# On-chip hand-over of the transposed activations to the FFN, a separate staging buffer for the first query tiles, and a re-spread of the weight-combination jobs

A Trainium2 kernel in raw Bass, reviewed for correctness before it was run.

## The reference

~~~python
import numpy as np
import jax
import jax.numpy as jnp
def _softmax(x, axis=-1):
    return jax.nn.softmax(x, axis=axis)
def _gelu(x):
    return jax.nn.gelu(x, approximate=True)
def _silu(x):
    return jax.nn.silu(x)
def _sigmoid(x):
    return jax.nn.sigmoid(x)
def _layernorm(x, axis=-1, eps=1e-05):
    m = jnp.mean(x, axis=axis, keepdims=True)
    v = jnp.var(x, axis=axis, keepdims=True)
    return (x - m) / jnp.sqrt(v + eps)
def _scatter_add(tgt, idx, src, axis=0):
    return tgt.at[idx].add(src)
def _segment_sum(src, seg, n):
    return jax.ops.segment_sum(src, seg, n)
kernel_name = 'mk_seq_preln_d1_jaxref_r4_d938a2'
def setup_inputs(seed: int=0):
    np.random.seed(seed)
    _w = jnp.asarray
    def _L0_attn_setup():
        import jax, jax.numpy as jnp
        import numpy as np
        H = 1024
        D = H // 4
        key = jax.random.key(seed)
        k1, k2, k3, k4, k5 = jax.random.split(key, 5)
        x = jax.random.normal(k1, (4, 1024, H), dtype=jnp.float32)
        s_in = 1.0 / np.sqrt(H)
        Wqkv = jax.random.normal(k2, (H, 3 * D), dtype=jnp.float32) * s_in
        bqkv = jax.random.normal(k3, (3 * D,), dtype=jnp.float32) * 0.01
        Wo = jax.random.normal(k4, (D, H), dtype=jnp.float32) * (1.0 / np.sqrt(D))
        bo = jax.random.normal(k5, (H,), dtype=jnp.float32) * 0.01
        return {'x': x, 'Wqkv': Wqkv, 'bqkv': bqkv, 'Wo': Wo, 'bo': bo}
    _L0_attn_in = _L0_attn_setup()
    def _L0_ffn_setup():
        import jax, jax.numpy as jnp
        import numpy as np
        HID, INT, LAT, NE, K = (1024, 2048, 512, 8, 2)
        LN_EPS = 1e-05
        def _layernorm(x, gamma, beta):
            mu = jnp.mean(x, axis=-1, keepdims=True)
            var = jnp.var(x, axis=-1, keepdims=True)
            return (x - mu) * jax.lax.rsqrt(var + LN_EPS) * gamma + beta
        key = jax.random.key(seed)
        ks = jax.random.split(key, 8)
        s = lambda d: 1.0 / np.sqrt(d)
        return {'hidden_states': jax.random.normal(ks[0], (4, 512, HID), jnp.float32), 'gate_w': jax.random.normal(ks[1], (HID, NE), jnp.float32) * s(HID), 'up_w': jax.random.normal(ks[2], (HID, INT), jnp.float32) * s(HID), 'down_w': jax.random.normal(ks[3], (INT, HID), jnp.float32) * s(INT), 'fc1_w': jax.random.normal(ks[4], (HID, LAT), jnp.float32) * s(HID), 'fc2_w': jax.random.normal(ks[5], (LAT, HID), jnp.float32) * s(LAT), 'expert_w': jax.random.normal(ks[6], (LAT, LAT), jnp.float32), 'ln_gamma': jnp.ones((HID,), jnp.float32), 'ln_beta': jnp.zeros((HID,), jnp.float32)}
    _L0_ffn_in = _L0_ffn_setup()
    _d = {'L0_attn_x': _L0_attn_in['x'], 'L0_attn_Wqkv': _L0_attn_in['Wqkv'], 'L0_attn_bqkv': _L0_attn_in['bqkv'], 'L0_attn_Wo': _L0_attn_in['Wo'], 'L0_attn_bo': _L0_attn_in['bo'], 'L0_ffn_gate_w': _L0_ffn_in['gate_w'], 'L0_ffn_up_w': _L0_ffn_in['up_w'], 'L0_ffn_down_w': _L0_ffn_in['down_w'], 'L0_ffn_fc1_w': _L0_ffn_in['fc1_w'], 'L0_ffn_fc2_w': _L0_ffn_in['fc2_w'], 'L0_ffn_expert_w': _L0_ffn_in['expert_w'], 'L0_ffn_ln_gamma': _L0_ffn_in['ln_gamma'], 'L0_ffn_ln_beta': _L0_ffn_in['ln_beta']}
    _x0 = _d['L0_attn_x']
    _d['L0_attn_x'] = jax.random.normal(jax.random.fold_in(jax.random.key(seed), 1), (2, 2048, 1024), dtype=_x0.dtype)
    del _x0
    return _d
def reference(L0_attn_x, L0_attn_Wqkv, L0_attn_bqkv, L0_attn_Wo, L0_attn_bo, L0_ffn_gate_w, L0_ffn_up_w, L0_ffn_down_w, L0_ffn_fc1_w, L0_ffn_fc2_w, L0_ffn_expert_w, L0_ffn_ln_gamma, L0_ffn_ln_beta):
    def _L0_attn_ref(x, Wqkv, bqkv, Wo, bo):
        import jax, jax.numpy as jnp
        import numpy as np
        H = 1024
        D = H // 4
        B, S, C = x.shape
        d = C // 4
        qkv = jnp.einsum('bsc,cf->bsf', x, Wqkv) + bqkv
        qkv = qkv.reshape(B, S, 3, d)
        q, k, v = (qkv[:, :, 0], qkv[:, :, 1], qkv[:, :, 2])
        scale = 1.0 / jnp.sqrt(jnp.float32(d)).astype(x.dtype)
        attn = jnp.einsum('bqd,bkd->bqk', q, k) * scale
        attn = jax.nn.softmax(attn, axis=-1)
        out = jnp.einsum('bqk,bkd->bqd', attn, v)
        return jnp.einsum('bqd,dc->bqc', out, Wo) + bo
    def _L0_ffn_ref(hidden_states, gate_w, up_w, down_w, fc1_w, fc2_w, expert_w, ln_gamma, ln_beta):
        import jax, jax.numpy as jnp
        import numpy as np
        HID, INT, LAT, NE, K = (1024, 2048, 512, 8, 2)
        LN_EPS = 1e-05
        def _layernorm(x, gamma, beta):
            mu = jnp.mean(x, axis=-1, keepdims=True)
            var = jnp.var(x, axis=-1, keepdims=True)
            return (x - mu) * jax.lax.rsqrt(var + LN_EPS) * gamma + beta
        logits = jnp.einsum('bsh,he->bse', hidden_states, gate_w)
        routing_weights, selected_experts = jax.lax.top_k(logits, K)
        h = jax.nn.relu(jnp.einsum('bsh,hi->bsi', hidden_states, up_w)) ** 2
        shared_out = jnp.einsum('bsi,ih->bsh', h, down_w)
        x_latent = jnp.einsum('bsh,hl->bsl', hidden_states, fc1_w)
        expert_out = jnp.einsum('bsl,lm->bsm', x_latent, expert_w)
        moe_out = expert_out * jnp.sum(routing_weights, axis=-1, keepdims=True)
        routed_out = jnp.einsum('bsl,lh->bsh', moe_out, fc2_w)
        return _layernorm(shared_out + routed_out, ln_gamma, ln_beta)
    x = L0_attn_x
    x = x + _L0_attn_ref(_layernorm(x, axis=-1), L0_attn_Wqkv, L0_attn_bqkv, L0_attn_Wo, L0_attn_bo)
    x = x + _L0_ffn_ref(_layernorm(x, axis=-1), L0_ffn_gate_w, L0_ffn_up_w, L0_ffn_down_w, L0_ffn_fc1_w, L0_ffn_fc2_w, L0_ffn_expert_w, L0_ffn_ln_gamma, L0_ffn_ln_beta)
    return x
_drawn_inputs = setup_inputs
def setup_inputs(seed=0):
    import zlib
    import numpy as np
    out = dict(_drawn_inputs(seed))
    spreads = {'L0_ffn_ln_gamma': (1.0, 0.2), 'L0_ffn_ln_beta': (0.0, 0.1)}
    factors = {'L0_attn_bqkv': 4.043, 'L0_attn_bo': 5.323}
    for name, (base, spread) in spreads.items():
        noise = np.random.default_rng([zlib.crc32(name.encode()), seed]).standard_normal(out[name].shape)
        drawn = base * np.exp(spread * noise) if base else spread * noise
        out[name] = jnp.asarray(drawn.astype(out[name].dtype))
    for name, factor in factors.items():
        out[name] = (out[name] * factor).astype(out[name].dtype)
    return out
~~~

## The kernel before

This version passed the check below.

Parts that the change does not touch are left out, as marked.

~~~python
from contextlib import ExitStack
import numpy as np
import concourse.bass as bass
from concourse import mybir
from concourse.alu_op_type import AluOpType as ALU
F32 = mybir.dt.float32
F32R = mybir.dt.float32r
AF = mybir.ActivationFunctionType
AX = mybir.AxisListType.X
EPS = 1e-5
KB = 1024
BASE = 1152
class Queue:
    def __init__(self, sem):
        self.sem, self.count, self.ops, self.known = sem, 0, [], {}
    def wait(self, *toks):
        for sem, val in toks:
            if self.known.get(sem.name, 0) < val:
                self.known[sem.name] = val
                self.ops.append(lambda e, s=sem, v=val: e.wait_ge(s, v))
    def put(self, fn, *toks, sig=True):
        self.wait(*toks)
# ... lines 23 to 34 left out
def transformer_layer(nc, x, wqk, wv, bqk, bv, wo, woT, bo, boc, gate, upfc, dn, expT, fc2, gamma, beta, out):
    ctx = ExitStack()
    sem = lambda name: ctx.enter_context(nc.semaphore(name))
    slab = ctx.enter_context(nc.sbuf_tensor("slab", [128, 229344 - BASE], mybir.dt.uint8))
    psum = ctx.enter_context(nc.psum_tensor("psum", [128, 4096], F32))
# ... lines 40 to 49 left out
    def dma(dst, src, sl, *toks, q=None):
        s = slot(sl)
        s.n += 16
        (q or sp).wait(*toks)
        (q or sp).ops.append(lambda e: e.dma_start(dst, src).then_inc(s.sem, 16))
        return (s.sem, s.n)
    def A(o, i, f, *toks, **kw):
# ... lines 57 to 77 left out
    qk_s = nc.dram_tensor("qk_s", (8, 4, 128, 512), F32).ap()
    v_s = nc.dram_tensor("v_s", (4096, 264), F32).ap()
    att_s = nc.dram_tensor("att_s", (4096, 1032), F32).ap()
    x1b_s = nc.dram_tensor("x1b_s", (4096, 1024), F32).ap()
    e2_s = nc.dram_tensor("e2_s", (2, 4, 128, 512), F32).ap()
    wu_s = nc.dram_tensor("wu_s", (7, 10, 128, 1024), F32).ap()
    wd_s = nc.dram_tensor("wd_s", (7, 10, 128, 1024), F32).ap()
    xT_s = nc.dram_tensor("xT_s", (8, 4, 128, 1024), F32).ap()
# ... lines 86 to 106 left out
    GR = small("GR", [128, 8, 8])
    mv1 = small("mv1", [128, 32, 2])
    SG = small("SG", [128, 2, 8])
    GX = small("GX", [128, 8])
# ... lines 111 to 126 left out
    def rstd(mv, ve, r, tm, a, b, *toks):
        V, R, T = ve[:, a:b], r[:, a:b], tm[:, a:b]
# ... lines 129 to 134 left out
    ETH, ETL = (at(n, [128, 4, 512], F32R, o) for n, o in (("ETH", 0), ("ETL", 8)))
# ... lines 136 to 138 left out
    ETR = at("ETR", [128, 4, 512], F32, 192.5)
    WQH, WQL = (at(n, [128, 4, 8, 128], F32R, o) for n, o in (("WQH", 64), ("WQL", 80)))
    WVH, WVL = (at(n, [128, 8, 264], F32R, o) for n, o in (("WVH", 96), ("WVL", 104.25)))
    WQR = at("WQR", [128, 4, 8, 128], F32, 144.5)
    WVR = at("WVR", [128, 8, 256], F32, 160.5)
    XA = [(at(f"XA{i}h", [128, 8, 512], F32R, 112.5 + 32 * i), at(f"XA{i}l", [128, 8, 512], F32R, 128.5 + 32 * i))
          for i in range(2)]
    RAW = [at(f"RAW{i}", [128, 4, 1024], F32, 176.5 + 16 * i) for i in range(2)]
    OUT = at("OUT", [128, 3, 512], F32, 208.5)
    bvb = at("bvb", [128, 264], F32, 214.5)
    STG = at("STG", [128, 2, 512], F32, 215.75)
    KH, KL = (at(n, [128, 2, 2048], F32R, o) for n, o in (("KH", 0), ("KL", 16)))
    VH, VL = (at(n, [128, 16, 256], F32R, o) for n, o in (("VH", 32), ("VL", 48)))
    QA = [(at(f"Q{i}h", [128, 2, 512], F32R, 112.5 + 8 * i), at(f"Q{i}l", [128, 2, 512], F32R, 116.5 + 8 * i))
          for i in range(2)]
    SA = at("SA", [128, 10, 1024], F32, 64)
    mx = at("mx", [128, 1024], F32, 176.6875)
    MB = at("MB", [128, 512], F32, 180.6875)
    ld_x = {}
    def load_x(t, tt, *toks):
        ld_x[t, tt] = dma(RAW[t % 2][:, tt, :], x[rows(t, tt)], f"raw{t % 2}{tt}", *toks)
    ld_e, ld_f = {}, {}
    def load_e(mt):
# ... lines 162 to 180 left out
    t_bv0 = dve.put(lambda e: e.memset(bvb[:, 256:264], 0.0))
    ld_bv = dma(bvb[:, 0:256], bv.rearrange("(a n) -> a n", a=1).to_broadcast([128, 256]), "bv")
    ld_wq = [dma(WQR[:, i], wqk[i], f"wq{i}") for i in range(4)]
    ld_wv = dma(WVR[:, :, :], wv, "wv")
    def split(h, lo, src, *toks):
        a = A(h, src, AF.Copy, *toks)
        hi_tok[0] = a
# ... lines 188 to 347 left out
    def pe_v(t, tt):
        h, lo = XA[t % 2]
        o = bank(v_bank(t, tt), 264)
        if t == 7:
            free = (ev_v[6, 2], ev_v[6, 3]) if tt < 2 else (xt_ev[7, 2],)
        elif tt < 2:
            free = (ev_v[t - 1, tt] if t else xt_ev[0, 3],)
        else:
            free = (xt_ev[t + 1, 3],)
        for k in range(8):
            xs = slice(128 * tt, 128 * tt + 128)
            mm(o, h[:, k, xs], WVH[:, k, :], k == 0, False, wsp[4], xs1[t, 3], *free)
            mm(o, h[:, k, xs], WVL[:, k, :], False, False)
            t_pv[t, tt] = mm(o, lo[:, k, xs], WVH[:, k, :], False, k == 7, sig=(k == 7))
    def ev_v_f(t, tt):
        s = out_slot(t)
        ev_v[t, tt] = TT(outs[s][:, 0:264], bank(v_bank(t, tt), 264), bvb[:, :], ALU.add, t_pv[t, tt], ld_bv, t_bv0, *out_tok.get(s, ()))
        out_at[t, 4 + tt] = s
    def st_v_f(t, tt):
        s = out_at[t, 4 + tt]
        st_v[t, tt] = dma(v_s[512 * t + 128 * tt:512 * t + 128 * tt + 128], outs[s][:, 0:264], f"out{s}", ev_v[t, tt], q=act)
        out_tok[s] = (st_v[t, tt],)
    kv_sp = {}
    stg = {"n": 0, "free": {}, "bufs": [STG[:, 0, :], STG[:, 1, :]], "pre": "stg"}
    def kv_load(b, what, k):
        s = stg["n"] % 2
        stg["n"] += 1
        stg[b, what, k] = s
        blk, half = 4 * b + k // 2, k % 2
        if what == "k":
            src = qk_s[blk, 2:4, :, 256 * half:256 * half + 256].rearrange("d p n -> p d n")
            toks = (st_qk[blk, 2], st_qk[blk, 3])
        else:
            src = v_s[2048 * b + 256 * k:2048 * b + 256 * k + 256, 0:256].rearrange("(t p) n -> p t n", t=2)
            toks = (st_v[blk, 2 * half], st_v[blk, 2 * half + 1])
        kv_ld[b, what, k] = dma(stg["bufs"][s].rearrange("p (a n) -> p a n", a=2), src, f"{stg['pre']}{s}", *toks,
                                *stg["free"].get(s, out_tok[3 + s]))
    def kv_split(b, what, k, *free):
        s = stg[b, what, k]
        if what == "k":
            h, lo = KH[:, :, 256 * k:256 * k + 256], KL[:, :, 256 * k:256 * k + 256]
        else:
            h, lo = VH[:, 2 * k:2 * k + 2, :], VL[:, 2 * k:2 * k + 2, :]
        b2 = stg["bufs"][s].rearrange("p (a n) -> p a n", a=2)
        kv_sp[b, what, k] = split(h, lo, b2, kv_ld[b, what, k], *free)
        stg["free"][s] = (kv_sp[b, what, k],)
    kv_ld = {}
    q_sp, q_ld = {}, {}
    def q_load_a(i, d):
        s = d
        q_ld[i, d] = dma(stg["bufs"][s], qk_s[i, d], f"{stg['pre']}{s}", st_qk[i, d], *stg["free"].get(s, ()))
    def q_split_a(i, d):
        q_sp[i] = split(QA[i % 2][0][:, d, :], QA[i % 2][1][:, d, :], stg["bufs"][d], q_ld[i, d], t_pv[6, 3])
        stg["free"][d] = (q_sp[i],)
    S_pe, S_ev, mx_t, ch = {}, {}, {}, {}
    MB_t, mxf = {}, {}
    def pe_S(i, k, *toks0, cs=(0, 1)):
        h, lo = QA[i % 2]
        b = i // 4
        for c in cs:
            kt, bk = 2 * k + c, 2 * (k % 2) + c
            toks = [kv_sp[b, "k", k], q_sp[i], *toks0]
            if 8 * i + k >= 2:
                toks.append(S_ev[divmod(8 * i + k - 2, 8)])
            if i > 0 and k == 1:
                toks.append(MB_t[i - 1])
            for d in range(2):
                ks = slice(128 * kt, 128 * kt + 128)
                mm(bank(bk), KH[:, d, ks], h[:, d, :], d == 0, False, *toks)
                mm(bank(bk), KH[:, d, ks], lo[:, d, :], False, False)
                last = c == 1 and d == 1
                S_pe[i, k] = mm(bank(bk), KL[:, d, ks], h[:, d, :], False, d == 1, sig=last)
    def sa(i, k):
        return (8 * i + k) % 10
    sa_free = {}
    def ev_S(i, k):
        s = sa(i, k)
        S_ev[i, k] = A(SA[:, s, :], psum[:, 1024 * (k % 2):1024 * (k % 2) + 1024], AF.Copy, S_pe[i, k], *sa_free.get(s, ()))
    def mx_op(i, k):
        s = SA[:, sa(i, k), :]
        if k == 1:
            mx_t[i, k] = TT(mx[:, :], SA[:, sa(i, 0), :], s, ALU.max, S_ev[i, 0], S_ev[i, 1], *(() if i else quad_st["qd"]))
        elif k > 1:
            mx_t[i, k] = TT(mx[:, :], mx[:, :], s, ALU.max, S_ev[i, k], mx_t[i, k - 1])
    def m_fold(i):
# ... lines 433 to 439 left out
    def m_bc(i, *free):
        for j in range(4):
            o, s = bank(3)[:, 128 * j:128 * j + 128], m4[:, j:j + 1].to_broadcast([128, 128])
            t = pe.put(lambda e, o=o, s=s: e.transpose(o, s, idn[:, :]), m4_t[i], sig=(j == 3))
        MB_t[i] = A(MB[:, :], bank(3), AF.Copy, t, *free)
    sub_t, exp_t, ph_t, pl_t, acc_t, pv_t = {}, {}, {}, {}, {}, {}
    def P_sub(i, k):
        s = SA[:, sa(i, k), :].rearrange("p (c n) -> p c n", c=2)
        mb = MB[:, :].rearrange("p (o n) -> p o n", o=1).to_broadcast([128, 2, 512])
        sub_t[i, k] = TT(s, s, mb, ALU.subtract, MB_t[i], S_ev[i, k])
    def P_exp(i, k):
        s = SA[:, sa(i, k), :]
        exp_t[i, k] = A(s, s, AF.Exp, sub_t[i, k], scale=1.0 / 16.0)
    U_AT = {1: 0, 2: 1, 4: 2, 5: 3, 6: 4, 7: 5, 3: 6}
    D_AT = {1: 0, 2: 1, 3: 2, 5: 3, 6: 4, 7: 5, 4: 6}
# ... lines 455 to 518 left out
    QB = [(at(f"QR{i}a", [128, 8, 512], F32, o), at(f"QH{i}a", [128, 7, 512], F32R, o + 16), at(f"QE{i}a", [128, 1, 512], F32, o + 30))
          for i, o in enumerate((0, 32))]
    QD, QE = ((at(f"QR{n}", [128, 8, 256], F32, o), at(f"QH{n}", [128, 7, 256], F32R, o + 8), None)
              for n, o in (("d", 176.5), ("e", 128.5)))
    QC = (at("QRc", [128, 8, 256], F32, 204.71875), at("QHc", [128, 7, 256], F32R, 212.71875), None)
# ... lines 524 to 526 left out
    for m, (kind, j) in enumerate(jobs):
        def run(kind=kind, j=j, b=m % 2, g0=4 + 11 * m // 2):
            for g, task in zip((0, 3, 4, 5, 5, 6, 7), quad_tasks(kind, j, *QB[b], f"q{b}", 512, 0, *quad_st.get(f"q{b}", t_e2all))):
                if g:
                    plan.add(g0 + g, task)
                else:
                    task()
        plan.add(4 + 11 * m // 2, run)
    for t in range(8):
# ... lines 536 to 550 left out
    for u in range(2, 8):
        b = 12 * (u - 1)
        for tt in range(4):
            if u > 2:
                plan.add(b - 13, lambda u=u, tt=tt: load_x(u, tt, xt_pe[u - 2, 3]))
            plan.add(b - 9 + tt, ln_stats, u, tt)
        plan.add(b - 6, ln_rstd, u, 0, 4)
        for tt in range(4):
            plan.add(b - 3 + tt // 2, ln_norm, u, tt)
        for a in range(4):
            plan.add(b + 2 * a, xt_tr, u, a)
            plan.add(b + 2 * a, lambda u=u, a=a, n=b + 2 * a + 1: plan.at.setdefault(n, []).insert(0, xt_evac(u, a)))
    for m, (buf, name, steps) in enumerate((
            (QD, "qd", (68, 70, 71, 72, 72, 72, 73)), (QD, "qd", (74, 76, 77, 78, 78, 78, 79)),
            (QD, "qd", (80, 82, 83, 84, 84, 84, 85)), (QD, "qd", (86, 87, 88, 89, 89, 89, 90)),
            (QE, "qe", (84, 86, 87, 88, 88, 88, 89)), (QE, "qe", (90, 91, "S0", "S1", "S1", "S1", "S2")),
            (QE, "qe", ("S3", "S4", "S5", "S6", "S6", "S6", "S7")))):
        def run(m=m, buf=buf, name=name, steps=steps):
            free = quad_st.get(name, (xt_pe[6, 3],) if name == "qd" else (t_pv[6, 3],))
            tasks = quad_tasks("d", 1 + m // 2, *buf, name, 256, m % 2, *free)
            tasks[0]()
            for n, task in zip(steps[1:], tasks[1:]):
                plan.add(n, task)
        plan.add(steps[0], run)
    for j, w in enumerate("kv"):
        for k in range(8):
            n = (67, 76)[j] + k
            plan.add(n, kv_load, 0, w, k)
            plan.add(n + 2, lambda w=w, k=k, j=j: kv_split(0, w, k, *quad_st[f"q{j}"]))
    for j in range(4):
        plan.add((84, 85, 88, 89)[j], q_load_a, j // 2, j % 2)
        plan.add((86, 87, 90, 91)[j], q_split_a, j // 2, j % 2)
    for g in range(96):
        t, n = divmod(g, 12)
        if g == 92:
            for k in range(8):
                pe_S(0, k, ev_qk[7, 2], ev_qk[7, 3], ev_v[6, 0], ev_v[6, 1])
                ev_S(0, k)
                mx_op(0, k)
                plan.run(f"S{k}")
            m_fold(0)
# ... lines 592 to 604 left out
    plan.run(96)
    t_A = t_pv[7, 3]
    PP = [(at(f"PH{i}", [128, 2, 512], F32R, o), at(f"PL{i}", [128, 2, 512], F32R, o + 4)) for i, o in enumerate((128.5, 136.5, 104))]
    WOH, WOL = (at(n, [128, 2, 1032], F32R, o) for n, o in (("WOH", 144.5), ("WOL", 152.5625)))
    WOR = at("WOR", [128, 2, 1024], F32, 160.625)
    WOT = at("WOT", [128, 8, 256], F32, 168.625)
    OH, OL = (at(n, [128, 2, 512], F32R, o) for n, o in (("OH", 160.625), ("OL", 164.625)))
    ATT = at("ATT", [128, 2, 1032], F32, 168.625)
    acc = at("acc", [128, 1024], F32, 182.6875)
    QR = at("QR", [128, 2, 512], F32, 186.6875)
    KVR = at("KVR", [128, 2, 512], F32, 190.6875)
    LA = at("LA", [128, 1032], F32, 190.6875)
    BO = at("BO", [128, 1024], F32, 194.71875)
    LX = at("LX", [128, 1024], F32, 198.71875)
    gred, boc_s = at("gred", [128, 2, 8], F32, 200.71875), at("boc_s", [128, 8], F32, 200.875)
    GW, WGS = at("GW", [128, 8, 8], F32, 198.71875), at("WGS", [8, 256], F32, 199.71875)
    T2 = at("T2", [128, 4, 8, 4, 32], F32, 204.71875)
    stg = {"n": 0, "free": {n: (xt_pe[7, 3], *quad_st["qd"]) for n in range(2)}, "bufs": [KVR[:, 0, :], KVR[:, 1, :]], "pre": "kvr"}
    ld_bo = [dma(BO[:, :], bo.rearrange("(a n) -> a n", a=1).to_broadcast([128, 1024]), "bo", xt_pe[7, 3])]
    ld_wo = dma(WOR[:, :, :], wo, "wo", t_A)
    wo_sp = {}
    def wo_split(d):
        wo_sp[d] = split(WOH[:, d, 0:1024], WOL[:, d, 0:1024], WOR[:, d, :], ld_wo)
    ld_boc = dma(boc_s[:, :], boc, "boc", xt_pe[7, 3])
    ld_wot = dma(WOT[:, :, :], woT, "wot", t_A)
    wg = {}
    def gate_sums():
        ge = GR[:, :, :].rearrange("p k e -> p e k")
        bc = boc_s[:, :].rearrange("p (k o) -> p k o", o=1).to_broadcast([128, 8, 8])
        a = TT(GW[:, :, :], GR[:, :, :], bc, ALU.mult, ld_g, ld_boc, xt_pe[7, 3])
        dve.put(lambda e: e.tensor_reduce(gred[:, 0, :], ge, axis=AX, op=ALU.add))
        wg["a"] = dve.put(lambda e: e.tensor_reduce(gred[:, 1, :], GW[:, :, :].rearrange("p k e -> p e k"), axis=AX, op=ALU.add), a)
    def gate_sums2():
        k = mm(bank(7, 16), one[:, :].to_broadcast([128, 128]), gred[:, :, :].rearrange("p a e -> p (a e)"), True, True,
               wg["a"], t_one, ev_v[7, 3], sig=True)
        wg["sg"] = CP(SG[:, :, :].rearrange("p a e -> p (a e)"), bank(7, 16), k)
    def wo_gate1():
        for k in range(8):
            t = mm(bank(6)[0:8, 0:256], GR[:, k, :], WOT[:, k, :], k == 0, k == 7, ld_g, ld_wot, ev_v[7, 2], sig=(k == 7))
        wg[0] = A(WGS[:, :], bank(6)[0:8, 0:256], AF.Copy, t, xt_pe[7, 3])
    def wo_gate2():
        for d in range(2):
            o, i = bank(6)[:, 256 + 8 * d:264 + 8 * d], WGS[:, 128 * d:128 * d + 128]
            t = pe.put(lambda e, o=o, i=i: e.transpose(o, i, idn[0:8, 0:8]), wg[0], sig=(d == 1))
        src = bank(6)[:, 256:272].rearrange("p (d e) -> p d e", d=2)
        wo_sp[1] = wg[1] = split(WOH[:, :, 1024:1032], WOL[:, :, 1024:1032], src, t)
    def q_load(i):
        q_ld[i] = dma(QR[:, :, :], qk_s[i, 0:2].rearrange("d p n -> p d n"), "qr", st_qk[i, 0], st_qk[i, 1],
                      *((q_sp[i - 1],) if i > 2 else (xt_pe[7, 3], *quad_st["qd"])))
    def q_split(i):
        q_sp[i] = split(QA[i % 2][0][:, :, :], QA[i % 2][1][:, :, :], QR[:, :, :], q_ld[i], S_pe[i - 2, 7])
    def pslot(i, k):
        return PP[(8 * i + k) % 3]
    def pfree(i, k):
        n = 8 * i + k - 3
        return (pv_t[n // 8, n % 8],) if n >= 0 else (t_A, *quad_st["qe"])
    def P_h(i, k):
        s = SA[:, sa(i, k), :].rearrange("p (c n) -> p c n", c=2)
# ... lines 663 to 748 left out
    def ln2_tasks(t, tt, LX, LA, BO, T2, bet, p, lx_free=(), la_free=(), t2_free=()):
# ... lines 750 to 758 left out
        def add1():
            s["k"] = TT(LX[:, :], LX[:, :], BO[:, :], ALU.add, s["x"], ld_bo[-1])
        def add2():
            s["k"] = TT(LX[:, :], LX[:, :], LA[:, 0:1024], ALU.add, s["k"], s["a"])
            if bet is None:
                s["b"] = dma(LA[:, 0:1024], beta.rearrange("(a n) -> a n", a=1).to_broadcast([128, 1024]), f"la{LX.name}", s["k"])
        def st1():
            bn(LX[:, 0:512], st[:, tt, 0:6], s["k"])
            s["st"] = bn(LX[:, 512:1024], st[:, tt, 6:12])
        def st2():
            k = aggr(mvA[:, tt, :], st[:, tt, :], s["st"], *((gl_t[t - 1, tt],) if t else ()))
            s["r"] = rstd(mvA, veA, rA, tA, tt, tt + 1, k, dev_t[0], *((ln2_tr[t - 1, tt],) if t else ()))
        def gate():
            k = TS(ga[:, :], GX[:, :], mv1[:, 4 * t + tt, 1:2], None, ALU.mult, ALU.bypass, s["g"], q=pool)
# ... lines 773 to 790 left out
        def store():
            x1b_st[t, tt] = dma(x1b_s[rows(t, tt)], LA[:, 0:1024], f"la{LX.name}", s["w"], q=act)
        def norm():
            s["n"] = TS(LX[:, :], LX[:, :], mvA[:, tt, 0:1], rA[:, tt:tt + 1], ALU.subtract, ALU.mult, s["r"])
        def trans():
            ln2_tr[t, tt] = dve.put(lambda e: e.transpose(
                T2[:, :, :, tt, :].rearrange("p m k r -> p k m r"), LX[:, :].rearrange("p (k m c) -> p k m c", k=8, m=4)), s["n"], *(t2_free() if callable(t2_free) else t2_free),
                *((xt_st[t - 1],) if t else ()))
        def xt(g):
            if tt == 3:
                src = T2[32 * g:32 * g + 32].rearrange("p m k t r -> p m (k t r)")
                xt_st[t] = dma(xT_s[t, g].rearrange("(m c) n -> c m n", m=4), src, "xt", ln2_tr[t, 3])
        return [load, gload, add1, add2, st1, st2, gate, addb, norm, trans, top2, store, *(lambda g=g: xt(g) for g in range(4))]
    def ln2_at(plan, c, at_, *args, **free):
        for n, task in zip(at_, ln2_tasks(*args, **free)):
            if n:
                plan.add(c + n, task)
            else:
                task()
    def P_exph(i, k):
        P_exp(i, k)
# ... lines 812 to 815 left out
    XS = [(at(f"XS{i}h", [128, 4, 512], F32R, 16 * i), at(f"XS{i}l", [128, 4, 512], F32R, 16 * i + 8),
           at(f"XS{i}r", [128, 4, 512], F32, 16 * i + 8)) for i in range(4)]
    RG = [[(at(f"RG{i}{h}h", [128, 2, 512], F32R, 16 * i + 8 * h), at(f"RG{i}{h}l", [128, 2, 512], F32R, 16 * i + 8 * h + 4),
            at(f"RG{i}{h}r", [128, 2, 512], F32, 16 * i + 8 * h + 4)) for h in range(2)] for i in range(4)]
    HB = [at(f"HB{i}", [128, 5, 2, 512], F32, o) for i, o in enumerate((64, 88, 128, 148))]
    WR = [at(f"WR{n}", [128, 2, 512], F32R, o) for n, o in enumerate((112, 116, 120, 124, 84, 108))]
    XT = [at(f"XT{i}", [128, 4, 8, 4, 32], F32, 16 * i) for i in range(4)]
    M_LX, M_LA, BETA, GAMMA = (at(n, [128, w], F32, o) for n, w, o in (
        ("M_LX", 1024, 168), ("M_LA", 1032, 172), ("BETA", 1024, 180.0625), ("GAMMA", 1024, 184.0625)))
    XL = [(at(f"XLX{i}", [128, 1024], F32, 16 * i), at(f"XLA{i}", [128, 1032], F32, 16 * i + 4),
           at(f"XBO{i}", [128, 1024], F32, 16 * i + 8.0625)) for i in range(4)]
    SB = at("SB", [128, 2, 512], F32, 176.0625)
    RES = [at(f"RES{i}", [128, 2, 512], F32, o) for i, o in enumerate((168, 172, 0, 4, 8, 12, 16, 20))]
    ZR = [at("ZR0", [128, 2, 4, 512], F32, 188.125), at("ZR1", [128, 2, 4, 512], F32, 204.125)]
    def chain(i, k):
        return (ph_t[i, k], pl_t[i, k], acc_t[i, k])
    def quarters(s):
        a, b, c, d = 0, 1, 2, 3
        for _ in range(s):
            a, b, c, d = b, d, c, a
        return HB[a], HB[b], HB[c], HB[d]
    def x_raw(s, name):
        if name in ("B11", "B21") and s == 0:
            return XS[0 if name == "B11" else 1][2][:, :, :]
        c, d = quarters(s)[2:]
        to, half = {"B11": (d, 0), "T1": (d, 0), "B21": (d, 1), "T4": (d, 1), "B12": (c, 0), "T3": (c, 0), "B22": (c, 1)}[name]
        return to[:, 2 * half:2 * half + 2].rearrange("p a b n -> p (a b) n")
    def xs_slot(s, name):
        return XS[({"B11": 0, "B21": 1, "T2": 2, "T3": 3, "T4": 0, "T1": 1, "B22": 2}[name] + s) % 4]
    x_ld, x_sp, x_tok = {}, {}, {}
    w_ld, w_free, up_pe, dn_pe, op_t = {}, {}, {}, {}, {}
    def x_load(s, c, r, free):
        raw = x_raw(s, ("B11", "B21", "B12", "B22")[2 * c + r])
        src = xT_s[2 * s + c, :, :, 512 * r:512 * r + 512].rearrange("g p n -> p g n")
        x_ld[s, c, r] = dma(raw, src, f"x{c}{r}", xt_st[2 * s + c], *free())
    def S_pe_end():
        return (S_pe[7, 7],)
    def x_piece(s, name, h):
        hi, lo, raw = xs_slot(s, name)
        src = raw[:, :, :] if name == "T2" else x_raw(s, name)
        if name in ("B11", "B21", "B22"):
            toks = [x_ld[s, int(name[2]) - 1, int(name[1]) - 1]]
        else:
            toks = [x_tok[s, name, h]]
        if name in ("B11", "B21"):
            if s:
                last = (2 * s + 1, 3)
                toks += [ln2_tr[last], x1b_st[last], gl_t[last]] if name == "B11" else [up_pe[s - 1, 3, 9], xt_st[2 * s + 1]]
        elif name == "T2":
            toks += [x_tok[s, "T4", h]]
        elif name == "T3":
            toks += [dn_pe[s - 1, 3, 9]] if s else [ln2_tr[1, 3], x1b_st[1, 3], gl_t[1, 3]]
        else:
            toks += [up_pe[s, {"T4": 1, "T1": 2, "B22": 6}[name], 9]]
        hs = slice(256 * h, 256 * h + 256)
        a = A(hi[:, :, hs], src[:, :, hs], AF.Copy, *toks)
        x_sp[s, name, h] = TT(lo[:, :, hs], src[:, :, hs], f(hi[:, :, hs]), ALU.subtract, a)
    SEQ_U = [(p, j) for p in (1, 2, 6, 7, 4, 5, 3) for j in range(10)]
    PRODS = [(1, 2, 6, 7, 4, 5, 3)] * 3 + [(1, 2, 6, 5, 3, 7, 4)]
    SEQ_D = [[(p, kt) for p in PRODS[s] for kt in range(10)] for s in range(4)]
    def w_slot(c):
        return c % 5 if c < 10 else (c - 10) % 6
    w_first = {0: lambda: (S_pe[7, 7],), 1: lambda: (wo_pe[6, 4],), 2: lambda: (wo_pe[6, 8],), 3: lambda: (wo_pe[6, 11],),
               4: lambda: (*chain(6, 7), pv_t[7, 0]), 5: lambda: (pv_t[7, 6],)}
    def w_load(c):
        s, n = divmod(c, 140)
# ... lines 882 to 884 left out
        else:
            p, j = SEQ_D[s][n - 70]
            src, kind = wd_s[D_AT[p], j], "d"
        toks = [t for hf in range(2) for t in quad_st.get((kind, j, hf), ())] if s == 0 else []
        k = w_slot(c)
        if k in w_free:
            toks += w_free[k]
        else:
            toks += w_first.get(k, w_first[0])()
        w_ld[c] = dma(f(WR[k][:, :, :]).rearrange("p a n -> p (a n)"), src, f"w{k}", *toks)
    filled = [0]
# ... lines 896 to 909 left out
    for k in range(8):
        plan.add(16 + k, kv_load, 1, "k", k)
        plan.add(18 + k, lambda k=k: kv_split(1, "k", k, S_pe[3, k]))
        plan.add(25 + k, kv_load, 1, "v", k)
        plan.add(27 + k, lambda k=k: kv_split(1, "v", k, pv_t[3, k]))
    t2_first = (xt_pe[7, 3], *(st_v[7, c] for c in range(4)), *(st_qk[7, c] for c in range(4)), q_sp[1])
    late = []
    def dn_half(plan, m, at_, free):
        for task in late:
            task()
        late.clear()
        if m < 18:
            tasks = quad_tasks("d", 1 + m // 2, *QC, "qc", 256, m % 2, *free())
            tasks[0]()
            for n, task in zip((*at_[:-1], at_[-1], at_[-1]) if at_ else (), tasks[1:6]):
                plan.add(n, task)
            late.append(tasks[6])
    for m in range(5):
        plan.add(3 * m, dn_half, plan, 7 + m, (3 * m + 1, 3 * m + 2, 3 * m + 2, 3 * m + 2), lambda m=m: quad_st["qc"] if m else t2_first)
    plan.add(15, lambda: [task() for task in late] and late.clear())
    BETA_A = at("BETA_A", [128, 1024], F32, 186.6875)
    ld_beta_a = []
    plan.add(45, lambda: ld_beta_a.append(dma(BETA_A[:, :], beta.rearrange("(a n) -> a n", a=1).to_broadcast([128, 1024]), "bea", q_sp[7])))
    for tt in range(4):
        def run(tt=tt, plan=plan):
            first = dict(lx_free=(xt_pe[7, 3], wg[1], wg["a"]), la_free=(kv_sp[1, "v", 7],), t2_free=quad_st["qc"]) if tt == 0 else {}
            ln2_at(plan, 37 + 4 * tt, (0, 0, 1, 1, 1, 1, 2, 2, 2, 3, 3, 3, 4, 4, 5, 5), 0, tt, LX, LA, BO, T2,
                   (BETA_A, ld_beta_a) if tt > 1 else None, (0, tt - 1) if tt else None, **first)
        plan.add(37 + 4 * tt, run)
    ffn_plan = Plan()
    x1_tile = ln2_tasks(1, 0, LX, LA, BO, T2, (BETA_A, ld_beta_a), (0, 3))
    for n, task in zip((53, 53, 61, 61, 61, 61, 65, 65), x1_tile):
        plan.add(n, task)
    for n, task in zip((-1, -1, -1, 0), x1_tile[8:12]):
        ffn_plan.add(n, task)
    def pv_step(i, k):
        pe_PV(i, k)
# ... lines 947 to 962 left out
    for i in range(7):
# ... lines 964 to 987 left out
        for g in range(12):
# ... lines 989 to 995 left out
                P_sub(i + 1, 2)
            if g == 5:
                P_exp(i + 1, 1)
            if g == 7:
                P_h(i + 1, 1)
                P_accl(i + 1, 1)
                if i + 2 < 8:
                    mx_op(i + 2, 0)
            if i == 6 and g == 0:
                x_load(0, 0, 0, S_pe_end)
                x_load(0, 0, 1, S_pe_end)
            if i == 6 and g == 4:
                w_fill(-3)
            if i == 6 and g in (8, 10):
                x_piece(0, "B11", g // 2 - 4)
            if i == 6:
                plan.run(56 + g)
    XNAME = {1: "B11", 2: "B21", 3: "B22", 4: "T4", 5: "T1", 6: "T2", 7: "T3"}
    bank_free = {}
    p1_t, q_t, v_t, u4_t = {}, {}, {}, {}
# ... lines 1016 to 1021 left out
        return psum[:, 512 * b:512 * b + 1024].rearrange("p (a n) -> p a n", a=2)
    def x_sum(s, name, h):
        hs = slice(256 * h, 256 * h + 256)
        raw = lambda n: x_raw(s, n)[:, :, hs]
        t2 = xs_slot(s, "T2")[2][:, :, hs]
        if name == "T1" and s:
            k = TT(raw("T1"), raw("B12"), raw("B11"), ALU.subtract, x_ld[s, 1, 0], x_sp[s, "B11", h])
        elif name == "T1":
            hi, lo, _ = xs_slot(s, "B11")
            k = TT(raw("T1"), raw("B12"), f(hi[:, :, hs]), ALU.subtract, x_ld[s, 1, 0], x_sp[s, "B11", h], wo_pe[7, 11])
            k = TT(raw("T1"), raw("T1"), f(lo[:, :, hs]), ALU.subtract, k)
        elif name == "T2":
            k = TT(t2, raw("B22"), raw("T1"), ALU.subtract, x_ld[s, 1, 1], x_tok[s, "T1", h], dn_pe[s - 1, 3, 9] if s else pv_t[7, 7])
        elif name == "T3":
            k = TT(raw("T3"), raw("B22"), raw("B12"), ALU.subtract, x_ld[s, 1, 1], x_tok[s, "T1", h])
        elif s:
            k = TT(raw("T4"), raw("B21"), t2, ALU.subtract, x_tok[s, "T2", h], x_sp[s, "B21", h])
        else:
            hi, lo, _ = xs_slot(s, "B21")
            k = TT(raw("T4"), f(hi[:, :, hs]), t2, ALU.subtract, x_tok[s, "T2", h], x_sp[s, "B21", h], wo_pe[7, 11])
            k = TT(raw("T4"), raw("T4"), f(lo[:, :, hs]), ALU.add, k)
        x_tok[s, name, h] = k
    def u_free(s, q, kp):
        if q == "A":
            return (op_t[s - 1, 5, kp],) if s else (chain(7, 4 + kp) if kp < 4 else chain(6, 6))
        if q == "B":
            return (op_t[s - 1, 3, kp],) if s else (chain(7, kp) if kp < 4 else (pv_t[7, 6],))
        if kp == 4:
            return (op_t[s - 1, 4 if q == "C" else 7, 4],) if s else (wo_pe[7, 11],)
        return (x_sp[s, (("T3", "B22") if q == "C" else ("T1", "T4"))[kp // 2], 1], *(() if s else (wo_pe[7, 11],)))
    def finish(s, h, c, kp, k):
        if kp < 4:
            k = A(h, h, AF.Relu, k)
            return A(h, h, AF.Square, k)
        sb = SB[:, c, :].rearrange("p (o n) -> p o n", o=1).to_broadcast([128, 2, 512])
        return TT(h, h, sb, ALU.mult, k, sb_t[2 * s + c])
    def u_evac(s, p, kp, b):
        A_, B_, C_, D_ = (q[:, kp] for q in quarters(s))
        k, src = up_pe[s, p, 2 * kp + 1], pair(b)
        if p == 1:
            t = p1_t[s, kp] = A(B_, src, AF.Copy, k, *u_free(s, "B", kp))
        elif p == 2:
            t = TT(A_, B_, src, ALU.add, k, p1_t[s, kp], *u_free(s, "A", kp))
            hA[s, kp] = finish(s, A_, 0, kp, t)
        elif p == 6:
            t = q_t[s, kp] = TT(B_, B_, src, ALU.add, k, p1_t[s, kp])
        elif p == 7:
            t = v_t[s, kp] = TT(C_, B_, src, ALU.add, k, q_t[s, kp], *u_free(s, "C", kp))
        elif p == 4:
            t = TT(D_, C_, src, ALU.add, k, v_t[s, kp], *u_free(s, "D", kp))
            hD[s, kp] = finish(s, D_, 0, kp, t)
        elif p == 5:
            t = TT(C_, C_, src, ALU.add, k, v_t[s, kp])
            hC[s, kp] = finish(s, C_, 1, kp, t)
# ... lines 1076 to 1096 left out
    def h_sum12(s, kp):
        A_, B_, C_, D_ = quarters(s)
        s1_t[s, kp] = TT(B_[:, kp], B_[:, kp], C_[:, kp], ALU.add, hB[s, kp], hC[s, kp])
        s2_t[s, kp] = TT(A_[:, kp], B_[:, kp], A_[:, kp], ALU.subtract, s1_t[s, kp], op_t[s, 1, kp])
    def h_sum4(s, kp):
        A_, B_, C_, D_ = quarters(s)
# ... lines 1103 to 1105 left out
    def h_op(s, m):
        p, kp = PRODS[s][m // 5], m % 5
        A_, B_, C_, D_ = quarters(s)
# ... lines 1109 to 1121 left out
    def z_evac(s, p, ts_, b, k):
        ZA, ZB, ZD, ZC = (ZR[r][:, c, ts_, :] for r in range(2) for c in range(2))
# ... lines 1124 to 1229 left out
    def bo_load(s):
        ld_bo.append(dma(XL[(1 + s) % 4][2][:, :], bo.rearrange("(a n) -> a n", a=1).to_broadcast([128, 1024]), "bo", up_pe[s, 5, 9]))
    plan = ffn_plan
    def chunk(c):
# ... lines 1234 to 1243 left out
    for s in range(4):
        u, d = 140 * s, 140 * s + 70
        if s:
            for n, (name, h) in enumerate((q, h) for q in ("T1", "T2", "T4", "T3") for h in range(2)):
                plan.add(u + 2 + n, x_sum, s, name, h)
            for h in range(2):
                plan.add(u + 9 + h, x_piece, s, "T2", h)
                plan.add(u + 11 + h, x_piece, s, "T3", h)
            for tt in range(4):
# ... lines 1253 to 1259 left out
        else:
            plan.add(-1, w_fill, -1)
            for tt in range(1, 4):
                def run(tt=tt, c=(0, 4, 7)[tt - 1]):
                    lx, la, p = (*XL[3][:2], None) if tt == 3 else (LX, LA, (1, tt - 1))
                    free = dict(lx_free=(pv_t[7, 7],), la_free=(pv_t[7, 7],)) if tt == 3 else {}
                    ln2_at(plan, c, LN2_U0[tt - 1], 1, tt, lx, la, BO, T2, (BETA_A, ld_beta_a), p, **free)
                plan.add((0, 4, 7)[tt - 1], run)
            for h in range(2):
                plan.add(2 + h, x_piece, 0, "B21", h)
            for m in range(6):
                plan.add(17 + 7 * m, dn_half, plan, 12 + m, [17 + 7 * m + n for n in (2, 3, 3, 4)], lambda m=m: quad_st["qc"] if m else (xt_st[1],))
            plan.add(59, dn_half, plan, 18, (), tuple)
            for r in range(2):
                plan.add(11, x_load, 0, 1, r, lambda: (pv_t[7, 7],))
            for n, (name, h) in enumerate((q, h) for q in ("T1", "T2", "T4", "T3") for h in range(2)):
                plan.add((13, 14, 15, 17)[n // 2], x_sum, s, name, h)
            for h in range(2):
                plan.add(16, x_piece, s, "T2", h)
                plan.add(18 + h, x_piece, s, "T3", h)
        for h in range(2):
            plan.add(u + (22 if s == 0 else 18) + h, x_piece, s, "T4", h)
            plan.add(u + 24 + h, x_piece, s, "T1", h)
            plan.add(u + 30 + h, x_piece, s, "B22", h)
        plan.add(u + 16, gate_bc, 2 * s, u_bank(s, 20))
# ... lines 1285 to 1290 left out
        if s < 3:
            plan.add(u + 61, bo_load, s)
            for q in range(8):
                def run(s=s, q=q, d=d):
                    free = {}
                    if q == 0:
                        free = dict(lx_free=(fin[s - 1, 0, 2],) if s else (att_st[7, 2], att_st[7, 3], wo_pe[7, 11]),
                                    la_free=(fin[s - 1, 0, 3],) if s else (att_st[7, 2], att_st[7, 3]),
                                    t2_free=lambda: (up_pe[s, 3, 9],))
                    elif q == 1:
                        free = dict(lx_free=(up_pe[s, 5, 9],), la_free=(up_pe[s, 5, 9],))
                    lx, la = XL[(1 + s) % 4][:2] if q % 2 else (M_LX, M_LA)
# ... lines 1303 to 1305 left out
            for r in range(2):
                plan.add(d + 40 + r, x_load, s + 1, 0, r, lambda s=s: (op_t[s, 7, 4],))
                plan.add(d + 58 + r, x_load, s + 1, 1, r, lambda s=s: (op_t[s, 4, 4],))
            for h in range(2):
                plan.add(d + 56 + h, x_piece, s + 1, "B11", h)
                plan.add(d + 60 + h, x_piece, s + 1, "B21", h)
        if s == 3:
# ... lines 1313 to 1382 left out
    for tt in range(5):
# ... lines 1384 to 1390 left out
        for c in (0, 1):
            if tt < 4:
                tail_out1(tt, c)
    sp.wait(*((s.sem, s.n) for s in slots.values()))
    with nc.Block() as block:
        @block.sync
# ... lines 1397 to 1411 left out
def kernel(**inputs):
# ... lines 1413 to 1417 left out
    W = a["L0_attn_Wqkv"]
# ... lines 1419 to 1439 left out
    for name, v in ins.items():
        v = _np.ascontiguousarray(v)
        arrays[f"in_{name}_dram"] = v
        args.append(nc.dram_tensor(f"in_{name}_dram", v.shape, _mybir.dt.from_np(v.dtype), kind="ExternalInput").ap())
    args.append(nc.dram_tensor("out_0_dram", (4096, 1024), _mybir.dt.float32, kind="ExternalOutput").ap())
# ... lines 1445 to 1448 left out
~~~

## The change

The first two transposed token tiles no longer travel through the DRAM scratch `xT_s`. `x_direct` copies them from `T2` straight into the buffers where the FFN expects its raw blocks, with the second tile's copies split over the SP and ACT queues. The first query tiles get their own staging area `STQ` in the dead `RAW1` space, so their loads no longer queue behind the K/V staging. Three down-projection half jobs move from the crowded end of the first phase into attention, where `QC` has room.

~~~diff
--- before.py
+++ after.py
@@ -146,8 +146,9 @@
     RAW = [at(f"RAW{i}", [128, 4, 1024], F32, 176.5 + 16 * i) for i in range(2)]
     OUT = at("OUT", [128, 3, 512], F32, 208.5)
     bvb = at("bvb", [128, 264], F32, 214.5)
     STG = at("STG", [128, 2, 512], F32, 215.75)
+    STQ = at("STQ", [128, 2, 512], F32, 194.71875)
     KH, KL = (at(n, [128, 2, 2048], F32R, o) for n, o in (("KH", 0), ("KL", 16)))
     VH, VL = (at(n, [128, 16, 256], F32R, o) for n, o in (("VH", 32), ("VL", 48)))
     QA = [(at(f"Q{i}h", [128, 2, 512], F32R, 112.5 + 8 * i), at(f"Q{i}l", [128, 2, 512], F32R, 116.5 + 8 * i))
           for i in range(2)]
@@ -393,13 +394,11 @@
         stg["free"][s] = (kv_sp[b, what, k],)
     kv_ld = {}
     q_sp, q_ld = {}, {}
     def q_load_a(i, d):
-        s = d
-        q_ld[i, d] = dma(stg["bufs"][s], qk_s[i, d], f"{stg['pre']}{s}", st_qk[i, d], *stg["free"].get(s, ()))
+        q_ld[i, d] = dma(STQ[:, d, :], qk_s[i, d], f"stq{d}", st_qk[i, d], q_sp[i - 1] if i else xt_pe[7, 3])
     def q_split_a(i, d):
-        q_sp[i] = split(QA[i % 2][0][:, d, :], QA[i % 2][1][:, d, :], stg["bufs"][d], q_ld[i, d], t_pv[6, 3])
-        stg["free"][d] = (q_sp[i],)
+        q_sp[i] = split(QA[i % 2][0][:, d, :], QA[i % 2][1][:, d, :], STQ[:, d, :], q_ld[i, d], t_pv[6, 3])
     S_pe, S_ev, mx_t, ch = {}, {}, {}, {}
     MB_t, mxf = {}, {}
     def pe_S(i, k, *toks0, cs=(0, 1)):
         h, lo = QA[i % 2]
@@ -560,12 +559,10 @@
         for a in range(4):
             plan.add(b + 2 * a, xt_tr, u, a)
             plan.add(b + 2 * a, lambda u=u, a=a, n=b + 2 * a + 1: plan.at.setdefault(n, []).insert(0, xt_evac(u, a)))
     for m, (buf, name, steps) in enumerate((
-            (QD, "qd", (68, 70, 71, 72, 72, 72, 73)), (QD, "qd", (74, 76, 77, 78, 78, 78, 79)),
-            (QD, "qd", (80, 82, 83, 84, 84, 84, 85)), (QD, "qd", (86, 87, 88, 89, 89, 89, 90)),
-            (QE, "qe", (84, 86, 87, 88, 88, 88, 89)), (QE, "qe", (90, 91, "S0", "S1", "S1", "S1", "S2")),
-            (QE, "qe", ("S3", "S4", "S5", "S6", "S6", "S6", "S7")))):
+            (QD, "qd", (68, 70, 71, 72, 72, 72, 73)), (QD, "qd", (75, 77, 78, 79, 79, 79, 80)),
+            (QD, "qd", (82, 85, 86, 87, 87, 87, 88)), (QE, "qe", (88, 91, "S0", "S1", "S1", "S1", "S2")))):
         def run(m=m, buf=buf, name=name, steps=steps):
             free = quad_st.get(name, (xt_pe[6, 3],) if name == "qd" else (t_pv[6, 3],))
             tasks = quad_tasks("d", 1 + m // 2, *buf, name, 256, m % 2, *free)
             tasks[0]()
@@ -577,10 +574,10 @@
             n = (67, 76)[j] + k
             plan.add(n, kv_load, 0, w, k)
             plan.add(n + 2, lambda w=w, k=k, j=j: kv_split(0, w, k, *quad_st[f"q{j}"]))
     for j in range(4):
-        plan.add((84, 85, 88, 89)[j], q_load_a, j // 2, j % 2)
-        plan.add((86, 87, 90, 91)[j], q_split_a, j // 2, j % 2)
+        plan.add((80, 80, 86, 86)[j], q_load_a, j // 2, j % 2)
+        plan.add((84, 85, 89, 90)[j], q_split_a, j // 2, j % 2)
     for g in range(96):
         t, n = divmod(g, 12)
         if g == 92:
             for k in range(8):
@@ -619,9 +616,9 @@
     gred, boc_s = at("gred", [128, 2, 8], F32, 200.71875), at("boc_s", [128, 8], F32, 200.875)
     GW, WGS = at("GW", [128, 8, 8], F32, 198.71875), at("WGS", [8, 256], F32, 199.71875)
     T2 = at("T2", [128, 4, 8, 4, 32], F32, 204.71875)
     stg = {"n": 0, "free": {n: (xt_pe[7, 3], *quad_st["qd"]) for n in range(2)}, "bufs": [KVR[:, 0, :], KVR[:, 1, :]], "pre": "kvr"}
-    ld_bo = [dma(BO[:, :], bo.rearrange("(a n) -> a n", a=1).to_broadcast([128, 1024]), "bo", xt_pe[7, 3])]
+    ld_bo = [dma(BO[:, :], bo.rearrange("(a n) -> a n", a=1).to_broadcast([128, 1024]), "bo", q_sp[1])]
     ld_wo = dma(WOR[:, :, :], wo, "wo", t_A)
     wo_sp = {}
     def wo_split(d):
         wo_sp[d] = split(WOH[:, d, 0:1024], WOL[:, d, 0:1024], WOR[:, d, :], ld_wo)
@@ -796,9 +793,11 @@
             ln2_tr[t, tt] = dve.put(lambda e: e.transpose(
                 T2[:, :, :, tt, :].rearrange("p m k r -> p k m r"), LX[:, :].rearrange("p (k m c) -> p k m c", k=8, m=4)), s["n"], *(t2_free() if callable(t2_free) else t2_free),
                 *((xt_st[t - 1],) if t else ()))
         def xt(g):
-            if tt == 3:
+            if tt == 3 and t == 1:
+                x_direct(1, g, ln2_tr[1, 3], pv_t[7, 7])
+            elif tt == 3 and t > 1:
                 src = T2[32 * g:32 * g + 32].rearrange("p m k t r -> p m (k t r)")
                 xt_st[t] = dma(xT_s[t, g].rearrange("(m c) n -> c m n", m=4), src, "xt", ln2_tr[t, 3])
         return [load, gload, add1, add2, st1, st2, gate, addb, norm, trans, top2, store, *(lambda g=g: xt(g) for g in range(4))]
     def ln2_at(plan, c, at_, *args, **free):
@@ -842,20 +841,31 @@
         return to[:, 2 * half:2 * half + 2].rearrange("p a b n -> p (a b) n")
     def xs_slot(s, name):
         return XS[({"B11": 0, "B21": 1, "T2": 2, "T3": 3, "T4": 0, "T1": 1, "B22": 2}[name] + s) % 4]
     x_ld, x_sp, x_tok = {}, {}, {}
+    XD = at("XD", [128, 2, 4096], F32, 0)
+    def x_direct(c, g, *toks):
+        for m in range(4):
+            src = T2[32 * g:32 * g + 32, m].rearrange("p (r k) t e -> p r (k t e)", r=2)
+            if c:
+                to = quarters(0)[2].rearrange("p a b n -> p (a b n)")[:, 0:4096].rearrange("p (r n) -> p r n", r=2)
+                to = to[32 * m:32 * m + 32, :, 512 * g:512 * g + 512]
+            else:
+                to = XD[32 * m:32 * m + 32, :, 2048 + 512 * g:2560 + 512 * g]
+            xt_st[c] = x_ld[0, c, 0] = x_ld[0, c, 1] = dma(to, src, f"xd{c}{m // 2}", *toks, q=act if c and m >= 2 else sp)
+            if m == 1:
+                xd_sp[c] = xt_st[c]
+    xd_sp = {}
     w_ld, w_free, up_pe, dn_pe, op_t = {}, {}, {}, {}, {}
     def x_load(s, c, r, free):
         raw = x_raw(s, ("B11", "B21", "B12", "B22")[2 * c + r])
         src = xT_s[2 * s + c, :, :, 512 * r:512 * r + 512].rearrange("g p n -> p g n")
         x_ld[s, c, r] = dma(raw, src, f"x{c}{r}", xt_st[2 * s + c], *free())
-    def S_pe_end():
-        return (S_pe[7, 7],)
     def x_piece(s, name, h):
         hi, lo, raw = xs_slot(s, name)
         src = raw[:, :, :] if name == "T2" else x_raw(s, name)
         if name in ("B11", "B21", "B22"):
-            toks = [x_ld[s, int(name[2]) - 1, int(name[1]) - 1]]
+            toks = [x_ld[s, int(name[2]) - 1, int(name[1]) - 1], *(() if s else (xd_sp[int(name[2]) - 1],))]
         else:
             toks = [x_tok[s, name, h]]
         if name in ("B11", "B21"):
             if s:
@@ -923,11 +933,11 @@
             tasks[0]()
             for n, task in zip((*at_[:-1], at_[-1], at_[-1]) if at_ else (), tasks[1:6]):
                 plan.add(n, task)
             late.append(tasks[6])
-    for m in range(5):
-        plan.add(3 * m, dn_half, plan, 7 + m, (3 * m + 1, 3 * m + 2, 3 * m + 2, 3 * m + 2), lambda m=m: quad_st["qc"] if m else t2_first)
-    plan.add(15, lambda: [task() for task in late] and late.clear())
+    for m in range(8):
+        plan.add(3 * m, dn_half, plan, 4 + m, (3 * m + 1, 3 * m + 2, 3 * m + 2, 3 * m + 2), lambda m=m: quad_st["qc"] if m else t2_first)
+    plan.add(24, lambda: [task() for task in late] and late.clear())
     BETA_A = at("BETA_A", [128, 1024], F32, 186.6875)
     ld_beta_a = []
     plan.add(45, lambda: ld_beta_a.append(dma(BETA_A[:, :], beta.rearrange("(a n) -> a n", a=1).to_broadcast([128, 1024]), "bea", q_sp[7])))
     for tt in range(4):
@@ -1001,10 +1011,10 @@
                 P_accl(i + 1, 1)
                 if i + 2 < 8:
                     mx_op(i + 2, 0)
             if i == 6 and g == 0:
-                x_load(0, 0, 0, S_pe_end)
-                x_load(0, 0, 1, S_pe_end)
+                for q in range(4):
+                    x_direct(0, q, ln2_tr[0, 3], S_pe[7, 7])
             if i == 6 and g == 4:
                 w_fill(-3)
             if i == 6 and g in (8, 10):
                 x_piece(0, "B11", g // 2 - 4)
@@ -1027,9 +1037,9 @@
         if name == "T1" and s:
             k = TT(raw("T1"), raw("B12"), raw("B11"), ALU.subtract, x_ld[s, 1, 0], x_sp[s, "B11", h])
         elif name == "T1":
             hi, lo, _ = xs_slot(s, "B11")
-            k = TT(raw("T1"), raw("B12"), f(hi[:, :, hs]), ALU.subtract, x_ld[s, 1, 0], x_sp[s, "B11", h], wo_pe[7, 11])
+            k = TT(raw("T1"), raw("B12"), f(hi[:, :, hs]), ALU.subtract, x_ld[0, 1, 0], xd_sp[1], x_sp[s, "B11", h], wo_pe[7, 11])
             k = TT(raw("T1"), raw("T1"), f(lo[:, :, hs]), ALU.subtract, k)
         elif name == "T2":
             k = TT(t2, raw("B22"), raw("T1"), ALU.subtract, x_ld[s, 1, 1], x_tok[s, "T1", h], dn_pe[s - 1, 3, 9] if s else pv_t[7, 7])
         elif name == "T3":
@@ -1269,10 +1279,8 @@
                 plan.add(2 + h, x_piece, 0, "B21", h)
             for m in range(6):
                 plan.add(17 + 7 * m, dn_half, plan, 12 + m, [17 + 7 * m + n for n in (2, 3, 3, 4)], lambda m=m: quad_st["qc"] if m else (xt_st[1],))
             plan.add(59, dn_half, plan, 18, (), tuple)
-            for r in range(2):
-                plan.add(11, x_load, 0, 1, r, lambda: (pv_t[7, 7],))
             for n, (name, h) in enumerate((q, h) for q in ("T1", "T2", "T4", "T3") for h in range(2)):
                 plan.add((13, 14, 15, 17)[n // 2], x_sum, s, name, h)
             for h in range(2):
                 plan.add(16, x_piece, s, "T2", h)
~~~

## The check

The check is the build for the chip, then a run in the instruction-level simulator with its race detector on. The run must end, and the outputs must be finite and agree with the reference within bounds. The ways it can end:

A. it passes
B. a data race: two accesses to the same memory (SBUF, PSUM or DRAM) that nothing orders, a PSUM bank conflict among them
C. a semaphore race: a wait that different increments can meet, or an increment or clear that is not ordered with a wait and can change what the wait sees
D. deadlock or hang: instructions wait on each other for ever, whether the build finds the cycle, the simulator stops, or the run times out
E. NaN or inf turns up in an output or on the way
F. wrong values: finite, but they differ from the reference by more than the check allows
G. a read of memory that was never written or still holds another tile's data, or an access out of bounds
H. the build refuses the kernel: no space, an operand or instruction that the hardware rules do not allow, or a check of the builder such as low-precision accumulation
I. the chip stops the program with an error

## The review, before the run

**Highest risk: `T2` reused under `x_direct(1, ...)`.**
- For c=1 there are 16 copies. m=0,1 go on SP with semaphore `xd10`; m=2,3 go on ACT with `xd11`. Each semaphore ends at 8·16 = 128.
- `xt_st[1]` is overwritten by every copy, so it ends as (`xd11`, 128). It says nothing about m=0,1; that half is only in `xd_sp[1]`.
- The consumers were patched: `x_piece` adds `xd_sp[...]` and the T1 sum adds `xd_sp[1]`. T2, T3 and T4 follow T1 on DVE.
- The `T2` recycler was not: `lambda m=m: quad_st["qc"] if m else (xt_st[1],)` at step 17.
- `T2` starts at 204.71875 KB with 4 KB per m, so m=0,1 fill 204.72–212.72. `QRc` is [128,8,256] F32 at 204.71875, exactly those 8 KB.
- The `QC` load therefore overwrites the source of the `xd10` copies while waiting only for `xd11`. Previously one `xt` semaphore covered all four transfers.
- Accidental order: DVE waits for `xd_sp[1]` at step 13, and ACT inherits that through T2's `x_piece` at step 16. An ACT-issued load would be safe.
- `dma` defaults to SP. SP's nearby waits are weight-slot tokens from PE chunks around 16, still on product 2 (B21). An indirect path through PSUM evacuation is possible but not visible.
- The Trainium skill's DMA page says DMAs on one queue are not an ordering substitute for a completion wait.

**`T2` after `x_direct(0, ...)`.** Transposes for t=1 wait only for `xt_st[0]`, that is `xd01`. DVE has already run the `lo` half of `x_piece(0,"B11")` at i=6, g=8/10, behind an ACT copy that waited for `xd_sp[0]`. Safe.

**Layout of `x_direct`.** The old path gave raw[32m+c, g, n] = T2[32g+c, m, 512r+n].
- c=0: `XD[..., r, 2048+512g]` lands at 8–16 KB and 24–32 KB, which are `XS0r` and `XS1r`.
- c=1: element 2048r+512g of `HB[2]` is the B12/B22 placement.
- Guards `S_pe[7,7]` and `pv_t[7,7]` are the old ones. Safe.
- `quarters(0)[2].rearrange` is called on an unsliced buffer, where visible SBUF code slices first. This is a small build risk.

**`STQ`.** It covers 194.72–198.72, inside `RAW1`.
- The first load waits for `xt_pe[7,3]`, traced at 78 before step 80. The second pair waits for `q_sp[0]`, set at 85 before 86.
- `BO` has the same address and now waits for `q_sp[1]`. `LA` ends at 194.71875, `LX` starts at 198.71875 and `QD` ends at 191.5. Safe.
- `q_split_a` at step 84 needs `t_pv[6,3]`; the old `QE` job already read that token at step 84. Safe.

**`STG` to `QC`.** The last `STG` reader is now `kv_split(0,"v",7)` at step 85. `t2_first` holds `q_sp[1]`, a later split through the same helper. Safe if `split` stays on ACT and DVE, as the old `STG` reuse already assumed.

**Half jobs.** Halves 0–3 run early, 4–11 in attention (steps 0–21) and 12–17 in the FFN, with none lost or repeated. The last attention half's computing ends at 23 and its store is flushed at 24, before `T2` is first needed around 40. `quad_st["qd"]` is final at 88 and `quad_st["qe"]` at S2, before their readers.

**Semaphores and deadlock.** Waits on `xd00`, `xd01`, `xd10` and `xd11` use final sums only, so no partial count can satisfy them. Each wait names a token already traced, so no cycle appears. ACT stalling on `ln2_tr[1,3]` costs only time.

**Numerics.** The same data reaches the same arithmetic, in full F32.

Least trust: the first FFN-phase `QC` load, guarded by `xt_st[1]` alone.

A 31%, B 52%, C 3%, D 1%, E 1%, F 3%, G 2%, H 6%, I 1%

Forecast: B

## The result

The version read memory that it had not written, or went out of bounds.

~~~text
RuntimeError: Attempt to read data for sbuf tensor XS0r_149 (id: 107) accessed memory that's potentially conflicting with
  - XD_224 (line 41, 
~~~

## The repair

A later version passed the same check. Against the failing version:

~~~diff
--- before.py
+++ after.py
@@ -829,19 +829,19 @@
     def chain(i, k):
         return (ph_t[i, k], pl_t[i, k], acc_t[i, k])
     def quarters(s):
         a, b, c, d = 0, 1, 2, 3
         for _ in range(s):
             a, b, c, d = b, d, c, a
         return HB[a], HB[b], HB[c], HB[d]
     def x_raw(s, name):
         if name in ("B11", "B21") and s == 0:
-            return XS[0 if name == "B11" else 1][2][:, :, :]
+            return XD[:, 0 if name == "B11" else 1, 2048:4096].rearrange("p (g n) -> p g n", g=4)
         c, d = quarters(s)[2:]
         to, half = {"B11": (d, 0), "T1": (d, 0), "B21": (d, 1), "T4": (d, 1), "B12": (c, 0), "T3": (c, 0), "B22": (c, 1)}[name]
         return to[:, 2 * half:2 * half + 2].rearrange("p a b n -> p (a b) n")
     def xs_slot(s, name):
         return XS[({"B11": 0, "B21": 1, "T2": 2, "T3": 3, "T4": 0, "T1": 1, "B22": 2}[name] + s) % 4]
     x_ld, x_sp, x_tok = {}, {}, {}
     XD = at("XD", [128, 2, 4096], F32, 0)
     def x_direct(c, g, *toks):
         for m in range(4):
~~~

## Why

The fault is that one set of bytes is written through one tensor and read through another.

The writer is new. `x_direct(0, q, ...)` takes the `else` branch and copies into `XD[32 * m:32 * m + 32, :, 2048 + 512 * g:2560 + 512 * g]`, where `XD = at("XD", [128, 2, 4096], F32, 0)`. One `r` of `XD` is 4096·4 bytes, or 16 KB. Element 2048 therefore lies 8 KB into it, and each `g` covers 2 KB. For r=0 the four values of `g` fill 8–16 KB, and for r=1 they fill 24–32 KB.

The reader was left as it was. For `s == 0`, `x_raw` still returns `XS[0 if name == "B11" else 1][2][:, :, :]`. Those tensors are `XS0r` at 8 KB and `XS1r` at 24 KB, each [128, 4, 512] F32, which is 8 KB. The address, the order of `g` and the length agree with the writer. The tensor does not.

In code order, at `i == 6` and `g == 0`, four calls of `x_direct` write the block as `XD`. At `g == 8`, `x_piece(0, "B11", 0)` issues `A(hi[:, :, hs], src[:, :, hs], AF.Copy, *toks)` with `src` taken from `XS0r`. That is the first read of `XS0r` in the printed code.

By then no printed line of this version has written through `XS0r`; the next to do so is the `T2` sum of `x_sum` at s=2. The old `x_load(0, 0, r, ...)` wrote through `x_raw` itself, so writer and reader shared the tensor, and this change removed it. The simulator finds the bytes belonging to `XD` and refuses the read. That matches the message, which names `XS0r_149` as the tensor read and `XD_224` as the conflict.

The second tile does not have this fault. `x_direct` with c=1 writes through `quarters(0)[2]`, and `x_raw` returns a view of that same `HB` buffer for `B12` and `B22`.

The repair is the one line in `x_raw`. It now returns `XD[:, 0 if name == "B11" else 1, 2048:4096].rearrange("p (g n) -> p g n", g=4)`. This view has the same bytes in the same order, reached through the tensor that the copies wrote. It covers both `B11` and `B21`. That `XS1r` would have been refused next follows from the code but was not run.

No copy, wait or address changes. The repair makes reader and writer agree on the tensor, and it corrects no data or ordering. The line has nothing to do with `STQ`, the `qd`/`qe` schedule, the `BO` wait or the `QC` loads. All of those stay as they were in the version that passed.

The message is cut off, so it shows neither the refused instruction nor any further conflicts. The placement at `g == 8` rests on code order. The definition of `at` is among the left-out lines, but the numbered names in the message show that `XD` and `XS0r` are separate tensors.

## On a chip

Only the checker objects, as far as the code shows: the two views have the same start, steps and dtype, and `x_piece` waits for `x_ld` and `xd_sp[0]`, the two semaphores of the copies. The Trainium skill's "SBUF — State Buffer" page describes an engine operand as a start address with steps and counts, so a tensor's name has no place in it. The failing version was not run on a chip.

## The review in hindsight

The review worked out the exact overlap and stopped there: "lands at 8–16 KB and 24–32 KB, which are `XS0r` and `XS1r`", then "Safe." It took equal addresses to be enough and did not ask which tensor the bytes belong to after the write. Setting `XD = at("XD", ...)` beside `return XS[...][2][:, :, :]` shows two tensors. Asking who now writes `XS0r`, with `x_load(0, 0, ...)` gone, would have found, in the printed code, no writer ahead of its first read. G was given 2%.

The forecast of B rested on the `QC` load guarded by `(xt_st[1],)` alone. The repair leaves that line as it is, and the repaired version passed with the race detector on, so the suspicion was not borne out. It is true that the token covers only half of the copies. What orders the other half against that load is not settled by the lines printed.

The small build risk seen in `quarters(0)[2].rearrange` did not appear either: that line also stands in the version that passed.

## What to carry to other kernels

When a buffer has several overlapping tensors laid over it, check which tensor each read goes through and which tensor last wrote those bytes; matching offsets and a correct wait are not enough for the simulator. When a change replaces the writer of a buffer, list every reader of the old one and confirm that it uses the new writer's tensor. A tensor still read but no longer written ahead of that read is a sign to look for.
